# A change to a kernel

A Trainium2 kernel in raw Bass. Each change is traced through the code before it is run; then its result is given, and at the end why.

## The inputs

The reference program's inputs, by name, type and shape:

~~~text
x: float32 [32, 128, 128]
ctx_1024: float32 [32, 128, 128]
mask_1x1xSxS2_ik0: int32 [1, 1, 128, 128]
L0_attn_Wq: float32 [128, 128]
L0_attn_bq: float32 [128]
L0_attn_Wk: float32 [32, 128]
L0_attn_bk: float32 [32]
L0_attn_Wv: float32 [32, 128]
L0_attn_bv: float32 [32]
L0_attn_Wo: float32 [128, 128]
L0_attn_bo: float32 [128]
L0_xattn_w_q: float32 [128, 128]
L0_xattn_b_q: float32 [128]
L0_xattn_w_k: float32 [128, 128]
L0_xattn_b_k: float32 [128]
L0_xattn_w_v: float32 [128, 128]
L0_xattn_b_v: float32 [128]
L0_xattn_w_o: float32 [128, 128]
L0_xattn_b_o: float32 [128]
L0_ffn_sg_w: float32 [256, 128]
L0_ffn_su_w: float32 [256, 128]
L0_ffn_sd_w: float32 [128, 256]
L0_ffn_router_w: float32 [8, 128]
L0_ffn_routing_bias: float32 [8]
L0_ffn_wg: float32 [8, 256, 128]
L0_ffn_wu: float32 [8, 256, 128]
L0_ffn_wd: float32 [8, 128, 256]
L1_attn_Wq: float32 [1024, 128]
L1_attn_Wk: float32 [1024, 128]
L1_attn_Wv: float32 [1024, 128]
L1_attn_Wo: float32 [128, 1024]
L1_attn_rel_bias: float32 [32, 16]
L1_xattn_Wq: float32 [128, 128]
L1_xattn_bq: float32 [128]
L1_xattn_Wk: float32 [128, 128]
L1_xattn_bk: float32 [128]
L1_xattn_Wv: float32 [128, 128]
L1_xattn_bv: float32 [128]
L1_xattn_Wo: float32 [128, 128]
L1_xattn_bo: float32 [128]
L1_ffn_router_w: float32 [128, 8]
L1_ffn_w1: float32 [8, 128, 128]
L1_ffn_w2: float32 [8, 128, 128]
L1_ffn_shared_gate_up: float32 [128, 256]
L1_ffn_shared_down: float32 [128, 128]
L1_ffn_shared_gate_w: float32 [128, 1]
~~~

## The kernel

This version passes the check below. Parts that the changes do not touch are left out, as marked.

~~~python
from contextlib import ExitStack
import numpy as np
import concourse.bass as bass
from concourse import mybir
ALU = mybir.AluOpType
ACT = mybir.ActivationFunctionType
AX = mybir.AxisListType
F32 = mybir.dt.float32
F32R = mybir.dt.float32r
BF16 = mybir.dt.bfloat16
I32 = mybir.dt.int32
B, S, D = 32, 128, 128
H, HD = 16, 8
G = 2
NG = B // G
GT = G * S
RING = 4
UNITS = 4
HU = H // UNITS
PARTS = 3
WINDOWS = ((0, PARTS), (1, PARTS), (2, PARTS))
ROWS = sum(hi - lo for lo, hi in WINDOWS) * HD
HALVES = 2
HH = H // HALVES
# ... lines 25 to 31 stand in the diff
    def __init__(self, reg, k):
        self.reg, self.k = reg, k
    def batch(self, mul, add=0):
        if self.reg is None:
            return self.k * mul + add
        return self.reg * (self.STEPS * mul) + (self.k * mul + add)
    def group(self, mul, add=0):
        if self.reg is None:
            return (self.k // G) * mul + add
        return self.reg * (self.STEPS // G * mul) + ((self.k // G) * mul + add)
    def turn(self, mul, add=0, ahead=0):
        k = (self.k + ahead) // self.STEPS + add
        return mul * k if self.reg is None else self.reg * mul + mul * k
    def pair(self, mul, ahead=0, add=0):
        k = (self.k // G + ahead) // 2 + add
        return mul * k if self.reg is None else self.reg * (self.STEPS // G // 2 * mul) + mul * k
    def has(self, lo, hi):
        return self.reg is not None or lo <= self.k <= hi
def need(engine, semaphore, value):
    if isinstance(value, int) and value <= 0:
        return
    engine.wait_ge(semaphore, value)
def apart(engine, t, turns):
    if t.reg is not None:
        engine.sem_inc(turns, 1)
class Semaphores:
    def __init__(self, nc):
        self.nc, self.made = nc, []
    def stage(self, name):
        def sem(label):
            self.made.append(self.nc.alloc_semaphore(f"{name}_{label}"))
            return self.made[-1]
        return sem
# ... lines 65 to 84 left out
            emit(At(i, k))
    for k in range(loop_to, last + 1):
        emit(At(None, k))
# ... lines 88 to 95 stand in the diff
        for staging, source, *_ in self.splits[self.LATE:] if late else self.early:
            n = source.shape[1]
            cuts = [n * i // self.PIECES for i in range(self.PIECES + 1)]
            found += [(staging[:, lo:hi], source[:, lo:hi]) for lo, hi in zip(cuts, cuts[1:]) if hi > lo]
        return found
    def load(self, nc, sp, step, of_steps, late, loaded, lo_made):
        pieces = self.pieces(late)
        if late and pieces and step == 0:
            sp.wait_ge(lo_made, 1)
# ... lines 105 to 110 stand in the diff
        else:
            act.wait_ge(late_loaded, 16 * len(self.pieces(True)))
        staging, _, hi, _ = self.splits[i]
        nc.scalar.copy(hi[:], staging[:]).then_inc(hi_made, 1)
    def on_pool(self, nc, pool, early_loaded, hi_made, lo_made, fold_step):
        def lo_of(i):
            staging, _, hi, lo = self.splits[i]
            pool.wait_ge(hi_made, i + 1)
            nc.gpsimd.tensor_tensor(lo[:], staging[:], hi[:].bitcast(F32), ALU.subtract).then_inc(lo_made, 1)
        early = range(min(self.LATE, len(self.splits)))
# ... lines 121 to 123 left out
        if self.folds:
            pool.wait_ge(early_loaded, 16 * len(self.pieces(False)))
        for staging, _, halves, total, factor in self.folds:
# ... lines 127 to 133 left out
        for i in range(len(early), len(self.splits)):
            lo_of(i)
class Norm:
    SHARES = (0, 4, 12, B)
    def __init__(self, nc, ctx):
        def sb(label, shape):
            return ctx.enter_context(nc.sbuf_tensor(label, shape, F32))
        self.stats = sb("norm_stats", [S, B, 6])
        self.moments = sb("norm_moments", [S, B, 2])
        self.var_eps = sb("norm_var_eps", [S, B])
        self.minus_half = sb("norm_minus_half", [S, B])
        self.rstd = sb("norm_rstd", [S, B])
# ... lines 146 to 155 left out
    def wait(self, dve, rstd_ready, t, last_batch):
        dve.wait_ge(rstd_ready, sum(last_batch >= lo for lo in self.SHARES[:-1]) if t.reg is None else len(self.SHARES) - 1)
    def normalise(self, nc, out, x_sb, batch):
        one = bass.ds(batch, 1)
        return nc.vector.tensor_scalar(out, row(x_sb, batch), self.moments[:, one, 0], self.rstd[:, one], ALU.subtract, ALU.mult)
    def take_stats(self, nc, x_sb, batch):
        one = bass.ds(batch, 1)
        return nc.vector.bn_stats(self.stats[:, one, :].rearrange("s a d -> s (a d)"), row(x_sb, batch))
def row(x_sb, batch):
    return x_sb[:, bass.ds(batch, 1), :].rearrange("s a d -> s (a d)")
def head_attention(nc, sem, name, x_sb, norm, ident, identb, QK, w, kv_src, mask, scale, prepare):
    with ExitStack() as ctx:
        def sb(label, shape, dt=F32):
            return ctx.enter_context(nc.sbuf_tensor(f"{name}_{label}", shape, dt))
        def psum(label, shape, dt=F32):
            return ctx.enter_context(nc.psum_tensor(f"{name}_{label}", shape, dt))
# ... lines 172 to 174 left out
        xn = sb("xn", [S, G, D])
        xnT = [sb(f"xnT{p}", [D, GT]) for p in range(RING)]
        kvT = [sb(f"kvT{p}", [D, GT]) for p in range(RING)] if kv_src is not None else xnT
        qk_full = sb("qk_full", [D, 2, GT])
        rest = sb("rest", [D, GT])
        parts = [sb(f"parts{p}", [D, 2, PARTS, GT], BF16) for p in range(2)]
# ... lines 181 to 187 stand in the diff
        o_tok = sb("o_tok", [S, H, HD])
        oT = sb("oT", [D, S])
        qk_dram = [nc.dram_tensor(f"{name}_qk_parts{p}", (2, PARTS, D, GT), BF16) for p in range(RING)]
        ps_max = psum("ps_max", [S, 2, HU * S])
        ps_exp = psum("ps_exp", [S, 2, HU * S])
# ... lines 193 to 196 left out
        ps_shiftT = ps_qk[0:SHIFT * H, 0, 0:S // 2].bitcast(BF16)
        o_spread = ps_pv[:, :].rearrange("q (h d) -> q h d", d=TILE)
        masked = mask is not None
# ... lines 200 to 211 left out
        moments_ready = sem("moments_ready")
        var_ready = sem("var_ready")
        rstd_ready = sem("rstd_ready")
# ... lines 215 to 220 stand in the diff
        kv_loaded = [sem(f"kv_loaded{p}") for p in range(RING)]
        qk_made = sem("qk_made")
        qk_ready = sem("qk_ready")
# ... lines 224 to 227 left out
        qk_placed = [sem(f"qk_placed{p}") for p in range(RING)]
        max_scored = sem("max_scored")
        max_taken = sem("max_taken")
        shift_hi = sem("shift_hi")
# ... lines 232 to 238 stand in the diff
        spread_ready = sem("spread_ready")
        spread_turned = sem("spread_turned")
        recip_ready = sem("recip_ready")
# ... lines 242 to 251 left out
        FIRST, LAST = -2 * FA - 1, B + 1
        LOOP_FROM, LOOP_TO = 4, 20
        block = ctx.enter_context(nc.Block())
        def slot(t, ahead=0):
            return (t.k // G + ahead) % RING
        def rows_of(half, n):
            return slice(half * BASE, half * BASE + n)
        def heads_of(u):
            half, first = u % HALVES, u // HALVES * HU
            return half, range(first, first + HU)
        @block.sync
        def _(sp):
            if kv_src is not None:
# ... lines 265 to 272 left out
            def emit(t):
                if t.k % 2 == 0 and t.has(-2 * LA, 2 * NG - 2 - 2 * LA):
                    p = slot(t, LA)
                    sp.wait_ge(qk_stored[p % 2], t.pair(16, LA, 1))
                    apart(sp, t, turns_sp)
                    need(sp, exp_scored, t.batch(UNITS))
                    apart(sp, t, turns_sp)
                    row = 0
                    for lo, hi in WINDOWS:
                        n = (hi - lo) * HD
                        for half in range(HALVES):
# ... lines 284 to 297 stand in the diff
                    apart(sp, t, turns_sp)
                    need(sp, qk_made, t.group(1, 3))
                    apart(sp, t, turns_sp)
                    sp.dma_start(kvT[p][:], kv_src[:, bass.ds(t.group(GT, (FA + 2) * GT), GT)]).then_inc(kv_loaded[p], 16)
                if t.k % 2 == 1 and t.has(-2 * FA + 1, 2 * NG - 2 * FA - 1):
                    p = slot(t, FA)
                    sp.wait_ge(split_step, t.group(SPLITS, (FA + 1) * SPLITS))
                    apart(sp, t, turns_sp)
                    need(sp, qk_placed[p], t.turn(96, 0, 2 * FA))
                    apart(sp, t, turns_sp)
                    sp.dma_start(qk_dram[p].ap().rearrange("c r f t -> f (c r) t"), parts[p % 2][:].rearrange("f c r t -> f (c r) t")).then_inc(qk_stored[p % 2], 16)
                if t.reg is None and t.k < LOOP_FROM:
# ... lines 310 to 315 stand in the diff
            norm.rstds(nc, pool, var_ready, rstd_ready)
            def split(t):
                a = 0
                made = parts[slot(t, FA) % 2]
                need(pool, qk_stored[slot(t, FA) % 2], t.pair(16, FA))
                apart(pool, t, turns_pool)
                for c in range(2):
                    pool.wait_ge(qk_ready, t.group(2, FA * 2 + c + 1))
# ... lines 324 to 326 left out
                    def did(ins):
# ... lines 328 to 330 left out
                        pool.wait_ge(split_step, t.group(SPLITS, FA * SPLITS + a))
                        apart(pool, t, turns_pool)
                    if masked and c == 0:
                        did(nc.gpsimd.tensor_tensor(qm[:].rearrange("f (j q) -> f j q", j=G), full.rearrange("f (j q) -> f j q", j=G),
                                                    any_all[:].unsqueeze(1).to_broadcast([D, G, S]), ALU.mult))
# ... lines 336 to 340 left out
            def emit(t):
                even = t.k % 2 == 0
                if even and t.has(-2 * FA, 2 * NG - 2 - 2 * FA):
                    split(t)
                    if t.k == -2 * FA:
                        pool.wait_ge(loaded, 16 * LOADS)
                    pool.wait_ge(xn_ready, t.group(1, FA + 1))
                    xg = x_sb[:, bass.ds(t.group(G, FA * G), G), :]
                    nc.gpsimd.tensor_tensor(xg, xg, bo[:].unsqueeze(1).to_broadcast([S, G, D]), ALU.add).then_inc(x_biased, 1)
            if masked:
                pool.wait_ge(mask_step, 8)
            steps(pool, emit, FIRST, LOOP_FROM, LOOP_TO, LAST)
            prepare.on_pool(nc, pool, prep_early, prep_hi, prep_lo, prep_fold)
        @block.vector
        def _(dve):
            norm.variances(nc, dve, moments_ready, var_ready)
# ... lines 357 to 371 left out
            def normalise(t):
                norm.wait(dve, rstd_ready, t, t.k + 2 * FA + 2)
                need(dve, xnT_made, t.group(1, FA + 1))
                for j in range(G):
                    last = norm.normalise(nc, xn[:, j, :], x_sb, t.group(G, (FA + 1) * G + j))
                last.then_inc(xn_ready, 1)
                if t.k == FIRST:
# ... lines 379 to 388 stand in the diff
                odd = t.k % 2 == 1
                maxima(t, 0)
                maxima(t, 1)
                if t.has(2, B + 1):
                    dve.wait_ge(y_made, t.batch(1, -1))
                    dve.wait_ge(x_biased, t.group(1, 0))
                    xb = row(x_sb, t.batch(1, -2))
                    nc.vector.tensor_tensor(xb, ps_out[:, 1, :], xb, ALU.add).then_inc(x_done, 1)
                maxima(t, 2)
                if t.has(1, B):
                    dve.wait_ge(spread_turned, t.batch(1, 0))
                    nc.vector.reciprocal(recip[:], o_spread[:, :, HD]).then_inc(recip_ready, 1)
                    dve.wait_ge(recip_ready, t.batch(1, 0))
# ... lines 402 to 412 stand in the diff
                    apart(dve, t, turns_dve)
                    norm.take_stats(nc, x_sb, t.batch(1, -2)).then_inc(stats_taken, 1)
                if odd and t.has(-2 * FA - 1, 2 * NG - 2 * FA - 3):
                    normalise(t)
            steps(dve, emit, FIRST, LOOP_FROM, LOOP_TO, LAST)
        @block.scalar
        def _(act):
            act.wait_ge(qk_loaded, 64)
            def exp_unit(t, u):
                act.wait_ge(exp_scored, t.batch(UNITS, u + 1))
                need(act, pv_done, t.batch(UNITS, -UNITS + u + 1))
                half, heads = heads_of(u ^ 1)
# ... lines 425 to 431 stand in the diff
                for i in range(len(prepare.splits)):
# ... lines 433 to 441 stand in the diff
                    nc.scalar.copy(oT_spread[:].rearrange("d u q -> d (u q)"), ps_pv[:, :]).then_inc(spread_ready, 1)
                if now:
                    exp_unit(t, 1)
                if front:
                    act.wait_ge(xnT_made, t.group(1, FA + 1))
                    need(act, qk_made, t.group(1, FA + 1 - RING))
                    need(act, v_made, t.group(1, FA + 1 - RING))
                    nc.scalar.copy(xnT[slot(t, FA)][:], ps_xv[:, 0, :]).then_inc(xnT_ready, 1)
                if now:
                    exp_unit(t, 2)
                if front:
                    act.wait_ge(qk_made, t.group(1, FA + 1))
                    need(act, split_step, t.group(SPLITS, FA * SPLITS))
                    nc.scalar.activation(qk_full[:, 0, :], ps_qk[:, 0, :], ACT.Identity, bias=bq[:, 0:1]).then_inc(qk_ready, 1)
                    nc.scalar.activation(qk_full[:, 1, :], ps_qk[:, 1, :], ACT.Identity, bias=bk[:, 0:1]).then_inc(qk_ready, 1)
                if now:
                    exp_unit(t, 3)
                if t.k % 2 == 1 and t.has(-3, 2 * NG - 5):
                    if t.k == -3:
                        act.wait_ge(v_filled, RING)
                    act.wait_ge(v_made, t.group(1, 3))
                    need(act, pv_done, t.batch(UNITS, -UNITS))
                    nc.scalar.copy(V[slot(t, 2)][:, :, :, 0:HD], ps_xv[:, 1, :].rearrange("s (j h d) -> s j h d", j=G, d=HD)).then_inc(v_ready, 1)
                if prev:
# ... lines 466 to 469 left out
                    nc.scalar.activation(oT[:], ps_out[:, 0, :], ACT.Identity, bias=bv[:, 0:1]).then_inc(oT_ready, 1)
            steps(act, emit, FIRST, LOOP_FROM, LOOP_TO, LAST)
        @block.tensor
        def _(pe):
            if masked:
                pe.wait_ge(mask_step, 3)
# ... lines 476 to 491 stand in the diff
                                     drop_q[:].unsqueeze(1).to_broadcast([S, HU, S]), start=True, stop=False, skip_group_check=True)
                if masked and with_exp:
                    nc.tensor.matmul(ps_exp[:, u % 2, :].rearrange("k (h q) -> k h q", h=HU), identb[:],
                                     drop_k[:].unsqueeze(1).to_broadcast([S, HU, S]), start=True, stop=False, skip_group_check=True)
                max_half, max_heads = heads_of(u)
                exp_half, exp_heads = heads_of(u ^ 1)
# ... lines 498 to 508 stand in the diff
                if with_exp:
                    last_exp.then_inc(exp_scored, 1)
            def values(t, u):
                p, j = (t.k - 1) // G % RING, (t.k - 1) % G
                half, heads = heads_of(u ^ 1)
# ... lines 514 to 516 left out
                pe.wait_ge(exp_done, t.batch(UNITS, -UNITS + u + 1))
                for i, h in enumerate(heads):
                    at = half * HH + h
                    last = nc.tensor.matmul(ps_pv[TILE * i:TILE * (i + 1), at // HU * S:(at // HU + 1) * S], V[p][:, j, at, :], E[:, half, h, :], start=True, stop=True)
                last.then_inc(pv_done, 1)
            def transpose_x(t):
                pe.wait_ge(xn_ready, t.group(1, FA + 1))
                need(pe, v_ready, t.group(1, 2))
                for j in range(G):
                    last = nc.tensor.transpose(ps_xv[:, 0, j * S:(j + 1) * S], xn[:, j, :], ident[:])
                last.then_inc(xnT_made, 1)
            def project_qk(t):
                p = slot(t, FA)
                if t.k == -2 * FA:
                    pe.wait_ge(qk_loaded, 64)
                pe.wait_ge(xnT_ready, t.group(1, FA + 1))
# ... lines 533 to 540 stand in the diff
                p = slot(t, 2)
                if t.k == -3:
                    pe.wait_ge(loaded, 16 * LOADS)
                pe.wait_ge(xnT_ready, t.group(1, FA + 1) if t.has(-2 * FA + 1, 2 * NG - 2 * FA - 1) else NG)
                need(pe, v_ready, t.group(1, 2))
                for j in range(G):
# ... lines 547 to 553 stand in the diff
            def turn_spread(t):
                pe.wait_ge(spread_ready, t.batch(1, 0))
                for u in range(UNITS):
                    last = nc.tensor.transpose(ps_pv[:, u * S:(u + 1) * S], oT_spread[:, u, :], ident[:])
                last.then_inc(spread_turned, 1)
            def turn_o(t):
                pe.wait_ge(o_ready, t.batch(1, 0))
                need(pe, x_done, t.batch(1, -1))
                nc.tensor.transpose(ps_out[:, 0, :], o_tok[:].rearrange("s h d -> s (h d)"), ident[:]).then_inc(oT_made, 1)
            def output(t):
                pe.wait_ge(oT_ready, t.batch(1, -1))
                need(pe, x_done, t.batch(1, -2))
# ... lines 566 to 572 stand in the diff
                    if prev and u < 2:
                        values(t, 2 * u)
                        values(t, 2 * u + 1)
                    if u == 0 and nxt:
# ... lines 577 to 581 left out
                    if u == 2 and prev:
# ... lines 583 to 587 left out
                if prev:
                    turn_o(t)
            steps(pe, emit, FIRST, LOOP_FROM, LOOP_TO, LAST)
KVH, WD = 4, 64
FEAT = KVH * WD
REP = H // KVH
RELS = 2 * S
HEAD_PAD = 32
def shared_head_attention(nc, sem, name, x_sb, norm, ident, folded, bias):
    with ExitStack() as ctx:
        def sb(label, shape, dt=F32):
            return ctx.enter_context(nc.sbuf_tensor(f"{name}_{label}", shape, dt))
        def psum(label, shape):
            return ctx.enter_context(nc.psum_tensor(f"{name}_{label}", shape, F32))
        wq, wk, wv, wo = folded
        xn = sb("xn", [S, G, D])
        xnT = [sb(f"xnT{p}", [D, GT]) for p in range(RING)]
        Q = [sb(f"Q{p}", [128, 2, GT]) for p in range(RING)]
        K = [sb(f"K{p}", [128, 2, GT]) for p in range(RING)]
        V = [sb(f"V{p}", [S, G, FEAT]) for p in range(RING)]
        scores = sb("scores", [S, 2, 2, S])
        neg_max = sb("neg_max", [S, KVH])
        E = sb("E", [S, KVH, S])
        sums = sb("sums", [S, KVH])
        recip = sb("recip", [S, KVH])
        probs = sb("probs", [S, KVH, S])
        probsT = sb("probsT", [S, KVH, S])
        oT = sb("oT", [128, 2, S])
        ps_scores = psum("ps_scores", [S, 2, 512])
        ps_pT = psum("ps_pT", [S, KVH, S])
# ... lines 618 to 620 left out
        ps_v = psum("ps_v", [S, G, FEAT])
# ... lines 622 to 629 left out
        FIRST, LAST, LOOP_FROM, LOOP_TO = -5, B, 4, 20
        block = ctx.enter_context(nc.Block())
        def par(t, off=0):
            return ((t.k + off) // G) % RING
        @block.gpsimd
        def _(pool):
            norm.rstds(nc, pool, var_ready, rstd_ready)
        @block.vector
        def _(dve):
            norm.variances(nc, dve, moments_ready, var_ready)
            def normalise(t):
                norm.wait(dve, rstd_ready, t, t.k + 6)
                need(dve, xT_made, t.group(1, 3))
                for j in range(G):
                    last = norm.normalise(nc, xn[:, j, :], x_sb, t.group(G, 3 * G + j))
                last.then_inc(xn_ready, 1)
            def emit(t):
                even = t.k % 2 == 0
                if t.has(-1, B - 2):
# ... lines 649 to 652 left out
                    nc.vector.tensor_tensor(probs[:], E[:], recip[:].unsqueeze(2).to_broadcast([S, KVH, S]), ALU.mult).then_inc(probs_ready, 1)
                if t.has(-2, B - 3):
                    dve.wait_ge(scored, t.batch(1, 3))
                    need(dve, exp_done, t.batch(1, 2))
                    nc.vector.tensor_tensor(scores[:], ps_scores[:, :, 0:2 * S].rearrange("q r (j k) -> q r j k", j=2), bias[:], ALU.add).then_inc(biased, 1)
# ... lines 658 to 665 left out
                if t.has(0, B - 1):
                    dve.wait_ge(y_made, t.batch(1, 1))
                    xb = row(x_sb, t.batch(1, 0))
                    nc.vector.tensor_tensor(xb, ps_xy[:, GT:GT + D], xb, ALU.add).then_inc(x_done, 1)
                if t.has(1, B):
                    dve.wait_ge(x_done, t.batch(1, 0))
                    apart(dve, t, turns_dve)
                    norm.take_stats(nc, x_sb, t.batch(1, -1)).then_inc(stats_taken, 1)
            steps(dve, emit, FIRST, LOOP_FROM, LOOP_TO, LAST)
        @block.scalar
        def _(act):
            def emit(t):
                now = t.has(0, B - 1)
                front = t.k % 2 == 0 and t.has(-4, 2 * NG - 6)
                if now:
                    act.wait_ge(pT_made, t.batch(1, 1))
                    need(act, pv_done, t.batch(1, 0))
                    nc.scalar.copy(probsT[:], ps_pT[:]).then_inc(pT_ready, 1)
                if front:
# ... lines 685 to 687 left out
                    nc.scalar.copy(xnT[par(t, 4)][:], ps_xy[:, 0:GT]).then_inc(xT_ready, 1)
                if t.has(-2, B - 3):
                    act.wait_ge(max_ready, t.batch(1, 3))
                    need(act, probs_ready, t.batch(1, 2))
                    for s in range(KVH):
                        last = nc.scalar.activation(E[:, s, :], scores[:, s // 2, s % 2, :], ACT.Exp, bias=neg_max[:, s:s + 1], accum_out=sums[:, s:s + 1])
                    last.then_inc(exp_done, 1)
                if front:
                    for i, (dst, src) in enumerate(((Q, ps_q), (K, ps_k))):
# ... lines 697 to 699 left out
                        nc.scalar.copy(dst[par(t, 4)][:], src[:]).then_inc(qk_ready, 1)
                if t.k % 2 == 1 and t.has(-1, 2 * NG - 3):
                    act.wait_ge(v_made, t.group(1, 2))
                    need(act, pv_done, t.batch(1, -1))
                    nc.scalar.copy(V[par(t, 1)][:], ps_v[:]).then_inc(v_ready, 1)
            steps(act, emit, FIRST, LOOP_FROM, LOOP_TO, LAST)
        @block.tensor
        def _(pe):
            def emit(t):
                even = t.k % 2 == 0
                now = t.has(0, B - 1)
                front = even and t.has(-4, 2 * NG - 6)
                if now:
                    pe.wait_ge(probs_ready, t.batch(1, 1))
                    need(pe, pT_ready, t.batch(1, 0))
                    for s in range(KVH):
                        last = nc.tensor.transpose(ps_pT[:, s, :], probs[:, s, :], ident[:])
                    last.then_inc(pT_made, 1)
                if t.has(-2, B - 3):
                    p, b = par(t, 2), t.k % G
                    pe.wait_ge(qk_ready, t.group(2, 4))
                    need(pe, biased, t.batch(1, 2))
                    for r in range(2):
                        rows = slice(r * WD, (r + 1) * WD)
                        for j in range(2):
                            last = nc.tensor.matmul(ps_scores[:, r, j * S:(j + 1) * S], Q[p][rows, j, b * S:(b + 1) * S], K[p][rows, j, b * S:(b + 1) * S],
                                                    start=True, stop=True)
                    last.then_inc(scored, 1)
                if front:
                    pe.wait_ge(xn_ready, t.group(1, 3))
                    need(pe, x_done, t.batch(1, 0))
                    for b in range(G):
                        last = nc.tensor.transpose(ps_xy[:, b * S:(b + 1) * S], xn[:, b, :], ident[:])
                    last.then_inc(xT_made, 1)
                if now:
                    p, b = par(t), t.k % G
# ... lines 736 to 750 left out
                if not even and t.has(-1, 2 * NG - 3):
                    pe.wait_ge(xT_ready, t.group(1, 2))
                    need(pe, v_ready, t.group(1, 1))
                    for b in range(G):
# ... lines 755 to 764 left out
NMG = B // MG
MT = MG * S
EXP = 8
# ... lines 768 to 785 left out
def experts(nc, sem, name, x_sb, norm, ident, w, matrices, layer):
    sigmoid_top2 = layer == 0
    chunks = CHUNKS[layer]
    rows = EXP + layer
# ... lines 790 to 795 left out
    with ExitStack() as ctx:
        def sb(label, shape, dt=F32, stack=ctx):
            return stack.enter_context(nc.sbuf_tensor(f"{name}_{label}", shape, dt))
# ... lines 799 to 807 left out
        with ExitStack() as front:
# ... lines 809 to 836 left out
            FIRST, LAST, LOOP_FROM, LOOP_TO = -1, NMG, 1, NMG - 1
# ... lines 838 to 857 left out
            def _(dve):
                norm.variances(nc, dve, moments_ready, var_ready)
                nc.vector.memset(combine[:], 0.0).then_inc(preset, 1)
                def emit(t):
                    if t.has(-1, NMG - 2):
                        norm.wait(dve, rstd_ready, t, MG * t.k + 2 * MG - 1)
# ... lines 864 to 869 left out
                def did(ins, semaphore=route_step):
                    nonlocal step
                    step += semaphore is route_step
# ... lines 873 to 890 left out
                for choice in range(2):
                    source = (probs, others)[choice]
# ... lines 893 to 909 left out
            def _(act):
                act.wait_ge(preset, 1)
                act.sem_inc(xnT_ready, 1)
                def emit(t):
                    if t.has(0, NMG - 1):
# ... lines 915 to 918 left out
                        nc.scalar.copy(xnT[t.k % 2][:], ps_xT[:, t.k % 2, :]).then_inc(xnT_ready, 1)
# ... lines 920 to 927 left out
                nc.scalar.copy(combineT[:], ps_cT[:]).then_inc(cT_ready, 1)
            @block.tensor
            def _(pe):
# ... lines 931 to 947 left out
                for q in range(4):
                    last = nc.tensor.transpose(ps_cT[:, q, :], combine[:, 8 * q:8 * q + 8, :].rearrange("s b e -> s (b e)"), ident[:])
                last.then_inc(cT_made, 1)
        def psum(label, shape):
            return ctx.enter_context(nc.psum_tensor(f"{name}_{label}", shape, F32))
# ... lines 953 to 969 left out
        FIRST, LAST, LOOP_FROM, LOOP_TO = -1, NMG, 1, NMG - 1
        both = [c for c in range(C) if chunks[c][0] is not None and chunks[c][1]]
# ... lines 972 to 975 left out
        def buffer(t, c, group=0):
# ... lines 977 to 979 left out
        def wait_lo(engine, t, c, group=0):
# ... lines 981 to 986 left out
        def _(sp):
# ... lines 988 to 996 left out
            pair_steps(sp, emit, FIRST, LOOP_FROM, LOOP_TO, LAST)
        @block.gpsimd
        def _(pool):
# ... lines 1000 to 1015 left out
            pair_steps(pool, emit, FIRST, LOOP_FROM, LOOP_TO, LAST)
        @block.vector
        def _(dve):
            dve.sem_inc(x_added, 1)
            def make_hidden(t, c):
# ... lines 1021 to 1027 left out
                if row is None or c in both:
# ... lines 1029 to 1047 left out
            def emit(t):
                now, prev = t.has(0, NMG - 1), t.has(1, NMG)
                for c in range(C):
                    if now:
                        make_hidden(t, c)
                    if now and c > 0:
                        take_lo(t, c - 1)
                    if prev and c == 0:
                        take_lo(t, C - 1, -1)
                    if prev and c == ADD_C:
                        dve.wait_ge(y_turned, t.batch(1, 1))
                        nc.vector.tensor_tensor(x_sb[:, bass.ds(t.batch(MG, -MG), MG), :], ps_tok[:], x_sb[:, bass.ds(t.batch(MG, -MG), MG), :],
                                                ALU.add).then_inc(x_added, 1)
                    if prev and c == ADD_C + 1:
                        dve.wait_ge(x_added, t.batch(1, 1))
                        apart(dve, t, turns_dve)
                        for j in range(MG):
                            last = norm.take_stats(nc, x_sb, t.batch(MG, j - MG))
                        last.then_inc(stats_taken, 1)
            pair_steps(dve, emit, FIRST, LOOP_FROM, LOOP_TO, LAST)
        @block.scalar
        def _(act):
# ... lines 1070 to 1075 left out
            def take_hi(t, c, group=0):
# ... lines 1077 to 1079 left out
                nc.scalar.copy(hidden_hi[b][:], hidden[b][:]).then_inc(hi_ready, 1)
            def emit(t):
                now, prev = t.has(0, NMG - 1), t.has(1, NMG)
                for c in range(C):
                    if now:
                        squash(t, c)
                    if now and c > 0:
                        take_hi(t, c - 1)
                    if prev and c == 0:
                        take_hi(t, C - 1, -1)
                    if prev and c == EVAC_C + LAG - 1:
                        act.wait_ge(down_done, t.batch(C, 0))
                        need(act, y_turned, t.batch(1, 0))
                        nc.scalar.copy(yT[:], ps_y[:, (t.k - 1) % 2, :]).then_inc(y_copied, 1)
            pair_steps(act, emit, FIRST, LOOP_FROM, LOOP_TO, LAST)
        @block.tensor
        def _(pe):
# ... lines 1097 to 1101 left out
            def first_products(t, c, group):
                k = (t.k + group) * C + c
                tokens_hi, tokens_lo = (v[:, bass.ds(t.batch(MT, group * MT), MT)] for v in (xh, xl))
# ... lines 1105 to 1119 left out
            def emit(t):
                now, prev = t.has(0, NMG - 1), t.has(1, NMG)
                for c in range(C):
                    if c + LAG < C and now:
# ... lines 1124 to 1126 left out
                    if now:
                        last_product(t, c)
                    if prev and c == TURN_C:
                        pe.wait_ge(y_copied, t.batch(1, 1))
                        need(pe, x_added, t.batch(1, 0))
                        for j in range(MG):
# ... lines 1133 to 1139 stand in the diff
        table = sb("table", [D, REP, HEAD_PAD])
# ... lines 1141 to 1152 stand in the diff
        @block.sync
        def _(sp):
            sp.dma_start(table[:], a["shared1_bias"]).then_inc(table_loaded, 16)
            sp.dma_start(buckets[:], a["shared1_buckets"]).then_inc(table_loaded, 16)
# ... lines 1157 to 1168 stand in the diff
            pool.wait_ge(ident_step, 1)
            nc.gpsimd.affine_select(out=ident[:], in_=ident[:], compare_op=ALU.not_equal, fill=1.0, base=0,
                                    pattern=[[-1, D]], channel_multiplier=1).then_inc(ident_step, 1)
            pool.wait_ge(ident_step, 2)
            nc.gpsimd.tensor_copy(identb[:], ident[:]).then_inc(ident_step, 1)
            pool.wait_ge(ident_step, 3)
            for half in range(HALVES):
                for p in range(RING // 2):
                    nc.gpsimd.memset(QK[p][half * BASE + 32:half * BASE + 64, 1], 1.0).then_inc(filled, 1)
        @block.vector
        def _(dve):
            nc.vector.memset(norm.minus_half[:], -0.5)
            for half in range(HALVES):
                for p in range(RING // 2, RING):
                    nc.vector.memset(QK[p][half * BASE + 32:half * BASE + 64, 1], 1.0).then_inc(filled, 1)
# ... lines 1184 to 1189 left out
            for i in range(QUARTERS):
                dve.wait_ge(x_loaded[i], 16)
                for b in range(i * B // QUARTERS, (i + 1) * B // QUARTERS):
                    last = norm.take_stats(nc, x_sb, b)
            last.then_inc(stats_taken, 1)
        @block.scalar
        def _(act):
            act.wait_ge(rel_made, 1)
            nc.scalar.copy(by_rel[:], ps_rel[:]).then_inc(rel_ready, 1)
# ... lines 1199 to 1202 left out
def store(nc, sem, out, x_sb):
    with nc.Block() as block:
        x_stored = sem("x_stored")
        @block.sync
        def _(sp):
            sp.dma_start(out.rearrange("b s d -> s b d"), x_sb[:]).then_inc(x_stored, 16)
            sp.wait_ge(x_stored, 16)
def decoder(nc, a, out):
    scale = HD ** -0.5
    with ExitStack() as ctx:
        def sb(stack, label, shape, dt=F32):
            return stack.enter_context(nc.sbuf_tensor(label, shape, dt))
        x_sb = sb(ctx, "x_sb", [S, B, D])
        norm = Norm(nc, ctx)
        ident, identb = sb(ctx, "ident", [D, D]), sb(ctx, "identb", [D, D], BF16)
        bias = sb(ctx, "bias", [S, 2, 2, S])
        QK = [sb(ctx, f"QK{p}", [D, 2, HH, GT], BF16) for p in range(RING)]
        def heads(sem, name, kv, mask, prepare):
            names = ("q", "k", "v", "o", "bq", "bk", "bv", "bo")
            head_attention(nc, sem, name, x_sb, norm, ident, identb, QK, {c: a[f"{name}_{c}"] for c in names}, kv, mask, scale, prepare)
# ... lines 1223 to 1228 left out
        def splits(staging, layer, made):
            whole = [sb(staging, f"experts{layer}_whole{i}", [128, len(CHUNKS[layer]), 128]) for i in range(Prepare.LATE)]
            return [(whole[i % Prepare.LATE][:, 0:n], a[f"experts{layer}_{kind}"], *made[2 * i:2 * i + 2])
                    for i, (kind, n) in enumerate(counts(layer).items())]
        def mixture(sem, layer, made):
# ... lines 1234 to 1241 stand in the diff
                made = matrices(first, 0)
                with ExitStack() as staging:
                    to_split = splits(staging, 0, made)
                    halves = sb(staging, "halves", [D, 2, FEAT])
                    folds = [(sb(staging, f"shared1_{c}_whole", [D, REP, FEAT]), a[f"shared1_{c}"], halves, total, factor)
                             for c, total, factor in zip("qkvo", folded, (1.0, 1.0 / REP, 1.0 / REP, 1.0))]
                    heads(sems.stage("cross0"), "cross0", a["ctxT"], None, Prepare(to_split, folds))
                sems.clear()
                mixture(sems.stage("experts0"), 0, made)
            shared_head_attention(nc, sems.stage("shared1"), "shared1", x_sb, norm, ident, folded, bias)
        with ExitStack() as second:
            made = matrices(second, 1)
            with ExitStack() as staging:
                heads(sems.stage("cross1"), "cross1", a["ctxT"], (a["mask"], a["maskT"]), Prepare(splits(staging, 1, made)))
            sems.clear()
            mixture(sems.stage("experts1"), 1, made)
        store(nc, sems.stage("store"), out, x_sb)
        sems.clear()
def head_weights(name, wq, bq, wk, bk, wv, bv, wo, bo):
    each = H * HD // wk.shape[0]
    def heads(m):
        return np.repeat(m.reshape(-1, HD, *m.shape[1:]), each if m.shape[0] != H * HD else 1, axis=0)
    def width_first(m):
        return np.swapaxes(heads(m), 0, 1).reshape(H * HD, *m.shape[1:])
    return {
        f"{name}_q": width_first(wq).T, f"{name}_bq": width_first(bq)[:, None],
        f"{name}_k": width_first(wk).T, f"{name}_bk": width_first(bk)[:, None],
        f"{name}_v": heads(wv).reshape(H * HD, -1).T, f"{name}_bv": heads(bv).reshape(-1, 1),
        f"{name}_o": wo.T, f"{name}_bo": np.tile(bo[None], (S, 1)),
    }
def layout(i):
# ... lines 1273 to 1283 left out
    def padded(*columns):
        m = np.zeros((columns[0].shape[0], SLOTS), np.float32)
        at = 0
        for c in columns:
            m[:, at:at + c.shape[1]] = c
            at += c.shape[1]
# ... lines 1290 to 1312 left out
    table = np.zeros((D, REP, HEAD_PAD), np.float32)
    table[:f["rel_bias"].shape[0], :, :KVH] = f["rel_bias"].reshape(-1, REP, KVH)
    rel = np.arange(RELS) - (S - 1)
# ... lines 1316 to 1320 left out
def kernel(**inputs):
# ... lines 1322 to 1325 left out
    aps = {k[3:]: nc.dram_tensor(k, v.shape, mybir.dt.from_np(v.dtype), kind="ExternalInput").ap() for k, v in arrays.items()}
    out = nc.dram_tensor("out", (B, S, D), F32, kind="ExternalOutput").ap()
    decoder(nc, aps, out)
    return run_bass_kernel_spmd(nc, [arrays], core_ids=[0]).results[0]["out"]
~~~

## The check

Each version is built for the chip and then run in the instruction-level simulator with its race detector on. The run must end, and the outputs must be finite and agree with the reference within bounds. A version can fail by a data race, a semaphore race, a deadlock, NaN or inf, wrong values, a read of memory that it has not written, or a refusal by the build. The simulator fills memory that was never written with NaN and refuses most reads of bytes that still belong to an earlier tile.

## Change 1, to the kernel above

~~~diff
--- before.py
+++ after.py
@@ -25,7 +25,7 @@
 BASE = 64
 TILE = 32
 SHIFT = 2
-FA, LA = 4, 3
+FA, LA, MA = 4, 3, 3
 EPS = 1e-5
 class At:
     STEPS = G * RING
@@ -88,8 +88,8 @@
 class Prepare:
     LATE = 2
     PIECES = 4
-    def __init__(self, splits=(), folds=()):
-        self.splits, self.folds = splits, folds
+    def __init__(self, splits=(), folds=(), by_rel=None):
+        self.splits, self.folds, self.by_rel = splits, folds, by_rel
         self.early = [*folds, *splits[:self.LATE]]
     def pieces(self, late):
         found = []
@@ -105,6 +105,15 @@
         each = -(-len(pieces) // of_steps)
         for staging, source in pieces[step * each:(step + 1) * each]:
             sp.dma_start(staging, source).then_inc(loaded, 16)
+    def spread_bias(self, sp, by_rel_stored):
+        source, by_rel_dram, _ = self.by_rel
+        sp.dma_start(by_rel_dram.ap(), source[0:KVH, :].unsqueeze(1).to_broadcast([KVH, S, RELS])).then_inc(by_rel_stored, 16)
+    def load_bias(self, sp, by_rel_stored, bias_loaded):
+        _, by_rel_dram, bias = self.by_rel
+        sp.wait_ge(by_rel_stored, 16)
+        for h in range(KVH):
+            sp.dma_start(bias[:, h % 2, h // 2, :], bass.AP(by_rel_dram, h * S * RELS + S - 1, [[RELS - 1, S], [1, S]])).then_inc(bias_loaded, 16)
+        sp.wait_ge(bias_loaded, 16 * KVH)
     def on_act(self, nc, act, i, early_loaded, late_loaded, hi_made):
         if i < self.LATE:
             act.wait_ge(early_loaded, 16 * len(self.pieces(False)))
@@ -181,7 +190,7 @@
         V = [sb(f"V{p}", [S, G, H, TILE]) for p in range(RING)]
         neg_max = sb("neg_max", [S, H])
         shift = sb("shift", [S, SHIFT, H], BF16)
-        shiftT = sb("shiftT", [SHIFT * H, S], BF16)
+        shiftT = [sb(f"shiftT{p}", [SHIFT * H, S], BF16) for p in range(2)]
         E = sb("E", [S, HALVES, HH, S])
         recip = sb("recip", [S, H])
         oT_spread = sb("oT_spread", [D, UNITS, S])
@@ -215,6 +224,7 @@
         v_filled = sem("v_filled")
         prep_early, prep_late = sem("prep_early"), sem("prep_late")
         prep_hi, prep_lo, prep_fold = sem("prep_hi"), sem("prep_lo"), sem("prep_fold")
+        by_rel_stored, bias_loaded = sem("by_rel_stored"), sem("bias_loaded")
         xn_ready = sem("xn_ready")
         xnT_made = sem("xnT_made")
         xnT_ready = sem("xnT_ready")
@@ -232,7 +242,7 @@
         shift_ready = sem("shift_ready")
         shiftT_made = sem("shiftT_made")
         shiftT_ready = sem("shiftT_ready")
-        shift_placed = sem("shift_placed")
+        shift_placed = [sem(f"shift_placed{p}") for p in range(2)]
         exp_scored = sem("exp_scored")
         exp_done = sem("exp_done")
         pv_done = sem("pv_done")
@@ -284,14 +294,15 @@
                             source = bass.AP(qk_dram[p], half * HH * GT, [[H * GT, n], [(PARTS + lo) * D * GT, 2], [1, HH * GT]])
                             sp.dma_start(QK[p][half * BASE + row:half * BASE + row + n].rearrange("r c h t -> r c (h t)"), source).then_inc(qk_placed[p], 16)
                         row += n
-                if t.has(-1, B - 2):
-                    p, j = (t.k + 1) // G % RING, (t.k + 1) % G
-                    sp.wait_ge(shiftT_ready, t.batch(1, 2))
+                if t.has(1 - MA, B - MA):
+                    p, j = (t.k + MA - 1) // G % RING, (t.k + MA - 1) % G
+                    turned = shiftT[(t.k + MA - 1) % 2]
+                    sp.wait_ge(shiftT_ready, t.batch(1, MA))
                     apart(sp, t, turns_sp)
                     for i in range(SHIFT):
                         for half in range(HALVES):
                             at = half * BASE + ROWS + i
-                            sp.dma_start(QK[p][at:at + 1, 0, :, j * S:j * S + S], shiftT[i * H + half * HH:i * H + (half + 1) * HH, :]).then_inc(shift_placed, 16)
+                            sp.dma_start(QK[p][at:at + 1, 0, :, j * S:j * S + S], turned[i * H + half * HH:i * H + (half + 1) * HH, :]).then_inc(shift_placed[(t.k + MA - 1) % 2], 16)
                 if kv_src is not None and t.k % 2 == 1 and t.has(-2 * FA - 1, 2 * NG - 2 * FA - 5):
                     p = slot(t, FA + 2)
                     need(sp, v_made, t.group(1, 3))
@@ -310,6 +321,10 @@
                     prepare.load(nc, sp, t.k - FIRST, LOOP_FROM - FIRST, False, prep_early, prep_lo)
                 if t.reg is None and LOOP_TO + 4 <= t.k < LOOP_TO + 7:
                     prepare.load(nc, sp, t.k - LOOP_TO - 4, 3, True, prep_late, prep_lo)
+                if prepare.by_rel is not None and t.reg is None and t.k == LOOP_TO:
+                    prepare.spread_bias(sp, by_rel_stored)
+                if prepare.by_rel is not None and t.k == LAST:
+                    prepare.load_bias(sp, by_rel_stored, bias_loaded)
             steps(sp, emit, FIRST, LOOP_FROM, LOOP_TO, LAST)
         @block.gpsimd
         def _(pool):
@@ -379,10 +394,10 @@
                     for p in range(RING):
                         nc.vector.memset(V[p][:], 1.0).then_inc(v_filled, 1)
             def maxima(t, u):
-                if t.has(-2, B - 3):
-                    dve.wait_ge(max_scored, t.batch(UNITS, 2 * UNITS + u + 1))
+                if t.has(-MA, B - MA - 1):
+                    dve.wait_ge(max_scored, t.batch(UNITS, MA * UNITS + u + 1))
                     if u == 0:
-                        need(dve, shift_ready, t.batch(1, 2))
+                        need(dve, shift_ready, t.batch(1, MA))
                     nc.vector.tensor_reduce(neg_max[:, HU * u:HU * u + HU], ps_max[:, u % 2, :].rearrange("q (h k) -> q h k", h=HU),
                                             AX.X, ALU.max, negate=True).then_inc(max_taken, 1)
             def emit(t):
@@ -402,11 +417,11 @@
                     need(dve, oT_made, t.batch(1, -1))
                     nc.vector.tensor_tensor(o_tok[:], o_spread[:, :, 0:HD], recip[:].unsqueeze(2).to_broadcast([S, H, HD]), ALU.mult).then_inc(o_ready, 1)
                 maxima(t, 3)
-                if t.has(-2, B - 3):
-                    dve.wait_ge(max_taken, t.batch(UNITS, 3 * UNITS))
-                    need(dve, shiftT_made, t.batch(1, 2))
+                if t.has(-MA, B - MA - 1):
+                    dve.wait_ge(max_taken, t.batch(UNITS, (MA + 1) * UNITS))
+                    need(dve, shiftT_made, t.batch(1, MA))
                     nc.vector.tensor_copy(shift[:, 0, :], neg_max[:]).then_inc(shift_hi, 1)
-                    dve.wait_ge(shift_hi, t.batch(1, 3))
+                    dve.wait_ge(shift_hi, t.batch(1, MA + 1))
                     nc.vector.tensor_tensor(shift[:, 1, :], neg_max[:], shift[:, 0, :], ALU.subtract).then_inc(shift_ready, 1)
                 if t.has(2, B + 1):
                     dve.wait_ge(x_done, t.batch(1, -1))
@@ -425,7 +440,7 @@
                 nc.scalar.activation(E[:, half, heads.start:heads.stop, :], ps_exp[:, u % 2, :].rearrange("k (h q) -> k h q", h=HU), ACT.Exp,
                                      scale=scale).then_inc(exp_done, 1)
             def emit(t):
-                now, nxt, prev = t.has(0, B - 1), t.has(-1, B - 2), t.has(1, B)
+                now, nxt, prev = t.has(0, B - 1), t.has(1 - MA, B - MA), t.has(1, B)
                 front = t.k % 2 == 0 and t.has(-2 * FA, 2 * NG - 2 - 2 * FA)
                 if now:
                     exp_unit(t, 0)
@@ -433,9 +448,10 @@
                     if t.k == LOOP_TO + 1 + i + (i == Prepare.LATE) * 4:
                         prepare.on_act(nc, act, i, prep_early, prep_late, prep_hi)
                 if nxt:
-                    act.wait_ge(shiftT_made, t.batch(1, 2))
-                    need(act, shift_placed, t.batch(64, 64))
-                    nc.scalar.copy(shiftT[:], ps_shiftT).then_inc(shiftT_ready, 1)
+                    q = (t.k + MA - 1) % 2
+                    act.wait_ge(shiftT_made, t.batch(1, MA))
+                    need(act, shift_placed[q], t.group(64, 64))
+                    nc.scalar.copy(shiftT[q][:], ps_shiftT).then_inc(shiftT_ready, 1)
                 if prev:
                     act.wait_ge(pv_done, t.batch(UNITS, 0))
                     need(act, spread_turned, t.batch(1, -1))
@@ -476,16 +492,16 @@
                 nc.tensor.matmul(ps_pv[:, 0:S], ones[:], keep[:, 1, :], start=True, stop=True).then_inc(mask_step, 1)
                 pe.wait_ge(mask_step, 8)
             def scores(t, u):
-                with_max, with_exp = t.has(-2, B - 3), t.has(0, B - 1)
-                q_of, e_of, j = slot(t, 1), slot(t), t.k % G
-                columns = slice(j * S, (j + 1) * S)
+                with_max, with_exp = t.has(-MA, B - MA - 1), t.has(0, B - 1)
+                q_of, e_of = (t.k + MA) // G % RING, slot(t)
+                max_of, exp_of = (slice(j * S, (j + 1) * S) for j in ((t.k + MA) % G, t.k % G))
                 if with_max:
                     if u == 0:
-                        pe.wait_ge(qk_placed[q_of], t.turn(96, 1, 2))
-                    need(pe, max_taken, t.batch(UNITS, 2 * UNITS + u - 1))
+                        pe.wait_ge(qk_placed[q_of], t.turn(96, 1, MA))
+                    need(pe, max_taken, t.batch(UNITS, MA * UNITS + u - 1))
                 if with_exp:
                     if u == 0:
-                        pe.wait_ge(shift_placed, t.batch(64, 64))
+                        pe.wait_ge(shift_placed[t.k % 2], t.group(64, 64))
                     need(pe, exp_done, t.batch(UNITS, u - 1))
                 if masked and with_max:
                     nc.tensor.matmul(ps_max[:, u % 2, :].rearrange("q (h k) -> q h k", h=HU), identb[:],
@@ -498,11 +514,11 @@
                 for i in range(HU):
                     if with_max:
                         rows, h = rows_of(max_half, ROWS), max_heads[i]
-                        last_max = nc.tensor.matmul(ps_max[:, u % 2, i * S:(i + 1) * S], QK[q_of][rows, 0, h, columns], QK[q_of][rows, 1, h, columns],
+                        last_max = nc.tensor.matmul(ps_max[:, u % 2, i * S:(i + 1) * S], QK[q_of][rows, 0, h, max_of], QK[q_of][rows, 1, h, max_of],
                                                     start=not masked, stop=True, skip_group_check=masked)
                     if with_exp:
                         rows, h = rows_of(exp_half, ROWS + SHIFT), exp_heads[i]
-                        last_exp = nc.tensor.matmul(ps_exp[:, u % 2, i * S:(i + 1) * S], QK[e_of][rows, 1, h, columns], QK[e_of][rows, 0, h, columns],
+                        last_exp = nc.tensor.matmul(ps_exp[:, u % 2, i * S:(i + 1) * S], QK[e_of][rows, 1, h, exp_of], QK[e_of][rows, 0, h, exp_of],
                                                     start=not masked, stop=True, skip_group_check=masked)
                 if with_max:
                     last_max.then_inc(max_scored, 1)
@@ -533,8 +549,8 @@
                 if kv_src is not None:
                     pe.wait_ge(kv_loaded[p], t.turn(16, 1, 2 * FA))
                 need(pe, qk_ready, t.group(2, 2 * FA))
-                if t.has(-1, B - 2):
-                    pe.wait_ge(shiftT_ready, t.batch(1, 2))
+                if t.has(1 - MA, B - MA):
+                    pe.wait_ge(shiftT_ready, t.batch(1, MA))
                 nc.tensor.matmul(ps_qk[:, 0, :], wq[:], xnT[p][:], start=True, stop=True)
                 nc.tensor.matmul(ps_qk[:, 1, :], wk[:], kvT[p][:], start=True, stop=True).then_inc(qk_made, 1)
             def project_v(t):
@@ -547,7 +563,8 @@
                     last = nc.tensor.matmul(ps_xv[:, 1, j * D:(j + 1) * D], kvT[p][:, j * S:(j + 1) * S], wv[:], start=True, stop=True)
                 last.then_inc(v_made, 1)
             def turn_shift(t):
-                pe.wait_ge(shift_ready, t.batch(1, 2))
+                pe.wait_ge(shift_ready, t.batch(1, MA))
+                need(pe, shiftT_ready, t.batch(1, MA - 1))
                 qk = t.group(2, 2 * FA if t.k % 2 == 0 else 2 * FA + 2)
                 need(pe, qk_ready, min(2 * NG, qk) if t.reg is None else qk)
                 nc.tensor.transpose(ps_shiftT, shift[:].rearrange("q i h -> q (i h)"), identb[:]).then_inc(shiftT_made, 1)
@@ -566,7 +583,7 @@
                 nc.tensor.matmul(ps_out[:, 1, :], oT[:], wo[:], start=True, stop=True).then_inc(y_made, 1)
             def emit(t):
                 even = t.k % 2 == 0
-                now, nxt, prev = t.has(0, B - 1), t.has(-1, B - 2), t.has(1, B)
+                now, nxt, prev = t.has(0, B - 1), t.has(1 - MA, B - MA), t.has(1, B)
                 front = even and t.has(-2 * FA, 2 * NG - 2 - 2 * FA)
                 for u in range(UNITS):
                     scores(t, u)
@@ -1133,7 +1150,7 @@
                             last = nc.tensor.transpose(ps_tok[:, j, :], yT[:, j * S:(j + 1) * S], ident[:])
                         last.then_inc(y_turned, 1)
             pair_steps(pe, emit, FIRST, LOOP_FROM, LOOP_TO, LAST)
-def load(nc, sem, a, x_sb, norm, ident, identb, QK, bias):
+def load(nc, sem, a, x_sb, norm, ident, identb, QK, by_rel):
     with ExitStack() as ctx:
         def sb(label, shape):
             return ctx.enter_context(nc.sbuf_tensor(f"load_{label}", shape, F32))
@@ -1141,12 +1158,9 @@
         table_halves = sb("table_halves", [D, 2, HEAD_PAD])
         table_mean = sb("table_mean", [D, HEAD_PAD])
         buckets = sb("buckets", [D, RELS])
-        by_rel = sb("by_rel", [HEAD_PAD, RELS])
-        by_rel_dram = nc.dram_tensor("by_rel_dram", (KVH, S, RELS), F32)
         ps_rel = ctx.enter_context(nc.psum_tensor("ps_rel", [HEAD_PAD, RELS], F32))
         ident_step, filled, stats_taken = sem("ident_step"), sem("filled"), sem("stats_taken")
         table_loaded, fold_step, rel_made, rel_ready = sem("table_loaded"), sem("fold_step"), sem("rel_made"), sem("rel_ready")
-        rel_stored, bias_loaded = sem("rel_stored"), sem("bias_loaded")
         QUARTERS = 4
         x_loaded = [sem(f"x_loaded{i}") for i in range(QUARTERS)]
         block = ctx.enter_context(nc.Block())
@@ -1157,12 +1171,6 @@
             for i in range(QUARTERS):
                 part = slice(i * B // QUARTERS, (i + 1) * B // QUARTERS)
                 sp.dma_start(x_sb[:, part, :], a["x"][part].rearrange("b s d -> s b d")).then_inc(x_loaded[i], 16)
-            sp.wait_ge(rel_ready, 1)
-            sp.dma_start(by_rel_dram.ap(), by_rel[0:KVH, :].unsqueeze(1).to_broadcast([KVH, S, RELS])).then_inc(rel_stored, 16)
-            sp.wait_ge(rel_stored, 16)
-            for h in range(KVH):
-                sp.dma_start(bias[:, h % 2, h // 2, :], bass.AP(by_rel_dram, h * S * RELS + S - 1, [[RELS - 1, S], [1, S]])).then_inc(bias_loaded, 16)
-            sp.wait_ge(bias_loaded, 16 * KVH)
         @block.gpsimd
         def _(pool):
             nc.gpsimd.memset(ident[:], 0.0).then_inc(ident_step, 1)
@@ -1234,8 +1242,11 @@
             name = f"experts{layer}"
             experts(nc, sem, name, x_sb, norm, ident, {c: a[f"{name}_{c}"] for c in ("router", "router_bias", "rank")}, made, layer)
         sems = Semaphores(nc)
-        load(nc, sems.stage("load"), a, x_sb, norm, ident, identb, QK, bias)
-        heads(sems.stage("self0"), "self0", None, None, Prepare())
+        with ExitStack() as relative:
+            by_rel = sb(relative, "by_rel", [HEAD_PAD, RELS])
+            by_rel_dram = nc.dram_tensor("by_rel_dram", (KVH, S, RELS), F32)
+            load(nc, sems.stage("load"), a, x_sb, norm, ident, identb, QK, by_rel)
+            heads(sems.stage("self0"), "self0", None, None, Prepare(by_rel=(by_rel, by_rel_dram, bias)))
         with ExitStack() as shared:
             folded = [sb(shared, f"shared1_{c}", [D, FEAT]) for c in "qkvo"]
             with ExitStack() as first:
~~~

### Trace

1. Hunks, in order.
- `MA = 3` is added.
- `Prepare` gains `by_rel`, `spread_bias` and `load_bias`.
- `shiftT` becomes two buffers; `shift_placed` becomes two semaphores; `by_rel_stored` and `bias_loaded` are added.
- SP places the shift of batch k+2 instead of k+1, and calls the two bias routines at k=20 and k=33.
- DVE takes maxima and the shift of batch k+3 instead of k+2.
- ACT copies `ps_shiftT` for batch k+2 into `shiftT[q]`.
- PE scores maxima for k+3. Slots, column halves, waits and the `nxt` ranges change, and `turn_shift` gains a wait.
- `load` loses the bias DMAs and their waits; `by_rel` and `by_rel_dram` move to `decoder`, around `load` and `self0`.

2. Maxima, indices. `q_of = (t.k + MA) // G % RING`, `max_of` uses `(t.k + MA) % G`. At k=-3: slot 0, j=0, batch 0. At k=-2: slot 0, j=1. At k=-1: slot 1, j=0. At k=5: batch 8, slot 0, j=0. At k=28: batch 31, slot 3, j=1. The placement wait is `t.turn(96, 1, MA)`: k=-3 gives 96, k=5 gives 192, k=28 gives 96*(3+1)=384. Each group gives three windows times two halves times 16 = 96, and batch 31 is the fourth use of slot 3. Counts and data agree. In the register loop eight steps are four groups, so slots repeat and each turn adds 96.

3. Is a slot refilled while still needed? SP at even k writes group k/2+3 over group k/2-1 after `need(sp, exp_scored, t.batch(UNITS))`, which means batches up to k-1 are scored. Group k/2-1 holds batches k-2 and k-1, whose maxima came even earlier on PE. At k=24 the wait is 96, covering batch 23, and the slot of group 15 last held 22 and 23. No early overwrite.

4. Does the earlier maximum find its group? Group g is stored at step 2g-7 and placed at 2g-6, and first wanted by PE at 2g-3. For g=0: store at -7, placement at -6, maximum at -3. SP in between has the shift DMAs (first at -2) and the kv load. For PE step k odd, SP must get through step k-3. The kv load at SP step k-4 wants v_made (k+1)/2, which `project_v` at PE step k-4 supplies. At k=1 that is v_made 1, from PE step -3. No cycle there.

5. DVE and PE over ps_max. PE unit n=4(k+3)+u needs `max_taken` n-1, which frees the bank used by n-2. At k=-3, u=0 and 1 skip and u=2 needs 1. DVE waits `max_scored` 4k+12+u+1, so 1 for the first unit and 128 for the last (k=28, u=3). `neg_max` is overwritten after `shift_ready` k+3, which is the subtraction for batch k+2. The shift is made after `max_taken` 4(k+4): 4 at k=-3, 128 at k=28. `shift_hi` k+4 starts at 1. These match both edges.

6. `shift` itself: DVE waits `shiftT_made` k+3 before writing batch k+3, and `turn_shift` at step k is the increment to k+3. At -3 it is 0, at -2 it is 1 and PE step -2 performs it, because `nxt` starts at 1-MA=-2. PE's `turn_shift` wants `shift_ready` k+3: 1 at -2, from DVE step -3; 32 at k=29, from DVE step 28. DVE at 28 wants 31 from PE step 28. Each side looks at an already reachable step.

7. ps_shiftT sits in `ps_qk`. Could a second transpose overwrite an uncopied one now that the lead grew? PE's scores wait at step k only proves batch k was placed, while the preceding transpose is batch k+1. The added `need(pe, shiftT_ready, t.batch(1, MA - 1))` demands k+2: 0 at -2, 1 at -1, 31 at 29. That covers batch k+1. For projections against transposes, the `qk_ready` wait at -2 is 6 (projections at -8, -6, -4), at -1 it is 8, at 24 it is min(32, 32). The reverse, `pe.wait_ge(shiftT_ready, t.batch(1, MA))` in `project_qk`, is 1 at -2. Lines 577 to 581, the order of the calls, are left out, but this wait had the same form before (count of the same step's turn), so the position that allowed it still does. PE and ACT are kept off one bank on both sides.

8. `shiftT` parity. ACT at k writes q=(k+2)%2 after `need(act, shift_placed[q], t.group(64, 64))`. k=-2 and -1 give 0; k=0 gives 64 on semaphore 0, which is batch 0; k=1 gives 64 on semaphore 1, batch 1; k=29 gives 960 on semaphore 1, fifteen odd batches through 29. SP reads `turned` with the same index after `shiftT_ready` k+3. PE's exponent wait `shift_placed[t.k % 2]` at `group(64, 64)` gives 64 for batch 0, 64 for batch 1, 1024 for batch 31. In the loop the register part is 4*64 per eight steps, four batches per parity.

9. Can two in-flight DMA sets fill one count? The Trainium skill's DMA page warns that early completions of a later DMA may satisfy a wait for an earlier one. Batch b+2 on the same parity is issued only after `shiftT_ready` for b+2, whose ACT copy waited for all 64 of batch b. The other parity has its own semaphore, so every shared threshold has one meaning.

10. Shift rows in QK: rows 48 and 49 of each half, part 0. Maxima read only 48 rows, the window DMAs write rows 0 to 47. Previous readers are exponent products of batch k-6; SP has waited at least 4(k-1), and at k=29 still has 96 from k=24, covering batch 23. Ordered.

11. Bias path. ACT writes `by_rel` in `load` with only `rel_ready`, whose sole printed waiter is removed. What orders the copy with SP's read in self0? The block boundary: a block's end likely separates engines; the read stands twenty-odd steps later as well. `spread_bias` runs once, at k=20 with no register; `load_bias` at 33 waits 16, then issues four DMAs and waits 64. `steps` emits to `last` inclusive. `bias` is next read in `shared_head_attention`, and `by_rel` outlives self0.

12. Names and space: `load` takes `by_rel` as a parameter; no printed use of `bias` or `rel_stored` remains there. Other `Prepare` calls leave `by_rel` None. Added SBUF is 256 bytes for `shiftT`, and 1 KiB for `by_rel` only in self0, which carries no staging. The total cannot be formed as CHUNKS is left out. Operand shapes and DMA engines are as before.

13. Weighing: no fault found. The riskiest new access is the transpose for batch k+2 into `ps_shiftT` while batch k+1 may still be copied, closed by `need(pe, shiftT_ready, t.batch(1, MA - 1))`. What remains is unseen space or semaphore totals, and the unwaited `by_rel` copy, resting on the block boundary. The forecast is a pass.

Verdict before the run: it passes the check (chance of passing: 88 in 100).

### Result

The version passed the check. It also gave the right result on a Trainium2 chip.

## Why change 1 passed

A near version failed with a data race:

~~~text
PsumBankConflict: PSUM bank conflict (core 0): PE WRITE(self0_ps_qk) and the earlier Activation READ(self0_ps_qk) both use PSUM bank 5, partitions 0-31, and nothing orders them: the earlier instruction is Activation instruction #16 and engine PE is only synchronized with Activation instructions through #15.
Prior Instruction I-1969 : ACT TensorCopy wait:S[self0_shiftT_made]>=2 out=[dt.bfloat16@self0_shiftT1_set:[[128, 32], [1, 128]]] in=[dt.bfloat16@self0_ps_qk_set:[[1024, 32], [1, 128]]]  update:S[self0_shiftT_ready]++1
[cut]
~~~

From that version to this one:

~~~diff
--- before.py
+++ after.py
@@ -565,4 +565,5 @@
             def turn_shift(t):
                 pe.wait_ge(shift_ready, t.batch(1, MA))
+                need(pe, shiftT_ready, t.batch(1, MA - 1))
                 qk = t.group(2, 2 * FA if t.k % 2 == 0 else 2 * FA + 2)
                 need(pe, qk_ready, min(2 * NG, qk) if t.reg is None else qk)
~~~

The easiest place to break was `ps_shiftT`, part of `ps_qk`. ACT must copy one transpose out before PE writes the next. Before the change, `turn_shift` at step k made batch k+1. The exponent scores of step k had already waited for batch k's placement, and therefore for its copy.

With `MA = 3` it makes batch k+2, so that wait covers k but not k+1. From step 1 on, `need(pe, exp_done, t.batch(UNITS, u - 1))` at u=0 asks for 4k-1, which ACT reaches in step k-1 after copying batch k+1. At step 0 it asks for -1 and is skipped, so the gap is there. The wait in `project_qk` exists on even steps only, up to step 22, and likely follows the turn.

The message fits step 0. ACT waits for `shiftT_made` 2 and copies batch 1 to `shiftT1`. Nothing made PE wait for that copy: `qk_ready` 8 is reached by the ACT work of step -2, `shift_placed[0]` 64 concerns batch 0, and DVE's `shiftT_made` wait proves the transpose, not the copy. PE's write is likely batch 2's transpose; the message prints no PE instruction.

`need(pe, shiftT_ready, t.batch(1, MA - 1))` asks for exactly 2 there, and is the only line that differs. The deciding rule is the message's: two engines may not use one PSUM bank and partitions unordered. The Trainium skill's PSUM page agrees, per bank and 32-partition quadrant: on the chip a collision raises an error and colliding reads mostly return wrong data. The near version on a chip: not run.

The trace in hindsight. The forecast was right. Step 7 decided it, naming batch k+1 and the added wait.

Two false steps. Step 7 says that PE's scores wait "only proves batch k was placed"; that holds for `shift_placed`, but from step 1 on the `exp_done` wait in the same `scores` call also proves batch k+1 copied, so the added wait is decisive only at step 0. Step 10 says "SP has waited at least 4(k-1)". The last `exp_scored` wait is at step 24, for 96, so this fails from k=26 (100) to k=29 (112). Its closing fact holds: 96 covers batch 23.

Step 7's order of turn and projection rests on left-out lines and an argument from the old form. Step 11's block boundary is inferred, not printed. The pass, under the race detector, leaves no fault there in the simulator, and it settles step 12's doubt about space.

To carry over. When a stage shared through one PSUM region is moved a step further ahead, recompute which batch each existing wait proves copied out, on odd and even steps separately, before the next write.
